# Batched graph network: attention, gated recurrent update, batch-normalised output layer

A Trainium2 kernel in raw Bass, and a series of changes to it. Each change is traced through the code, then its result is given.

Every engine runs its own program inside one `nc.Block()`, and semaphores alone order them. A first loop over the `B` batches builds a float16 high and low part of a 16 by 16 block matrix in `mat`, chunk by chunk: the tensor engine transposes and multiplies, the vector engine forms `a_sum_b` and `k_f32_b`, the scalar engine applies `Sigmoid` and writes the high part, and GpSimd writes the low part. A second loop runs the attention layer, the message and gated-update layer and the third layer for each batch, with five-slot rings `pos_b` and `neg_b` in `scr` holding the attention masks. Partial sums gather in the PSUM tensors `tp` and `acc`, and results pass through the scratch tensors `xs` and `vs`. A last loop reads those back four batches at a time and stores the output.

## The inputs

The reference program's inputs, by name, type and shape:

~~~text
x: float32 [8, 2048, 64]
adj: float32 [8, 2048, 2048]
L0_gnn_U: float32 [2048, 16]
L0_gnn_w_scale: float32 []
L1_gnn_W: float32 [64, 64]
L1_gnn_a: float32 [128, 1]
L2_gnn_W1: float32 [64, 64]
L2_gnn_b1: float32 [64]
L2_gnn_W2: float32 [64, 64]
L2_gnn_b2: float32 [64]
L2_gnn_W_ih: float32 [192, 64]
L2_gnn_b_ih: float32 [192]
L2_gnn_W_hh: float32 [192, 64]
L2_gnn_b_hh: float32 [192]
L3_gnn_gamma: float32 [64]
L3_gnn_beta: float32 [64]
L3_gnn_W: float32 [64, 64]
L3_gnn_b: float32 [64]
~~~

## The kernel

This version passes the check below. Parts that the changes do not touch are left out, as marked.

~~~python
from contextlib import ExitStack
import concourse.bass as bass
from concourse import mybir
ALU = mybir.AluOpType
ACT = mybir.ActivationFunctionType
AX = mybir.AxisListType.X
F32 = mybir.dt.float32
F16 = mybir.dt.float16
BF16 = mybir.dt.bfloat16
I32 = mybir.dt.int32
P = 128
CB = 4
MAT_SCALE = 1024.0
VEC_SCALE = 64.0
UNSCALE = 1.0 / (MAT_SCALE * VEC_SCALE)
ATT_SCALE = 1024.0
RING = 5
WARM = (68, 36, 10, 24)
FIN = 4
LEAD = 1
LATE = 3
STEEP = float(2 ** 40)
LN_EPS = 1e-5
BN_EPS = 1e-5
DEG_EPS = 1e-12
RSQRT_STEPS = 11
LN_STEPS = 6 + RSQRT_STEPS
U_SCALE = 16.0
W_SCALE = 256.0
class Chain:
    def __init__(self, eng, sem, base):
        self.eng, self.sem, self.base, self.n = eng, sem, base, 0
    def do(self, ins):
        ins.then_inc(self.sem, 1)
        self.n += 1
    def settle(self, back=0):
        self.eng.wait_ge(self.sem, self.base + (self.n - back))
    def link(self, ins):
        self.do(ins)
        self.settle()
def rsqrt(ch, eng, y, x, t):
    yi = y.bitcast(I32)
    ch.link(eng.tensor_scalar(t.bitcast(I32), x.bitcast(I32), 1, None, ALU.logical_shift_right))
    ch.link(eng.tensor_scalar(yi, t.bitcast(I32), -1.0, 1597463007.0, ALU.mult, ALU.add))
    for _ in range(3):
        ch.link(eng.scalar_tensor_tensor(out=t, in0=y, scalar=-0.5, in1=y, op0=ALU.mult, op1=ALU.mult))
        ch.link(eng.tensor_tensor(t, t, x, ALU.mult))
        ch.link(eng.scalar_tensor_tensor(out=y, in0=t, scalar=1.5, in1=y, op0=ALU.add, op1=ALU.mult))
def gnn_kernel(nc, x, adj, U, w_scale, L1W, L1a, W1, b1, W2, b2, W_ih, b_ih, W_hh, b_hh,
               gamma, beta, L3W, L3b, out, xs, vs):
    B, N, C = x.shape
    R = U.shape[1]
    NB = N // P
    NQ = NB // CB
    D = C + 1
    UK = 3 * R
    chunks = [(n, k) for n in range(NB) for k in range(n // CB + 1)]
    NCH = len(chunks)
# ... lines 59 to 61 left out
    NUP = sum(1 for c in off_diag if c > 0)
    UPS = ((NUP + 1) // 2, NUP // 2)
    TCH = NB * NQ
# ... lines 65 to 69 left out
    with ctx:
        def sb(name, shape, dt):
            return ctx.enter_context(nc.sbuf_tensor(name, shape, dt))
        def sem(name):
            return ctx.enter_context(nc.semaphore(name))
# ... lines 75 to 77 left out
        s1row = cols[:, 0, :, :].rearrange("p i c -> p (i c)")
        m1T = s1row
        h_att = s1row[:, 0:NB * C].rearrange("p (i c) -> p i c", c=C)
        h_sq = s1row[:, NB * C:2 * NB * C].rearrange("p (i c) -> p i c", c=C)
        c16 = cols[:, 1, :, :].rearrange("p i c -> p (i c)").bitcast(F16)
        hs = c16[:, 0:NB * P].rearrange("p (i c) -> p i c", c=P)
# ... lines 84 to 86 left out
        cat = sb("cat", [P, NB, 2 * C + 1], F32)
        h = cat[:, :, C:2 * C]
        h1 = cat[:, :, C:2 * C + 1]
        xt = sb("xt", [P, NB, C], F32)
        vec = sb("vec", [P, NB, 2 * D], F16)
        vec_d = sb("vec_d", [P, NB, 2 * D], F16)
        u_st = vec_d[:, :, :].rearrange("p i c -> p (i c)")[0:UK, 0:N]
        vout = vec_d[:, :, :].bitcast(F32)
        tmp = sb("tmp", [P, NB, D], F32)
        scr = sb("scr", [P, 6 * 512], F32)
        a_sum_b = scr[:, 0:1024].rearrange("p (s n) -> p s n", s=2)
        s_sig_b = scr[:, 1024:2048].rearrange("p (s n) -> p s n", s=2)
        k_f32_b = scr[:, 2048:3072].rearrange("p (s n) -> p s n", s=2)
        half = scr[:, :].bitcast(F16).rearrange("p (s n) -> p s n", n=512)
        pos_b, neg_b = half[:, 0:RING, :], half[:, RING:2 * RING, :]
        t_rz = scr[:, 0:512].rearrange("p (i c) -> p i c", i=CB)
        t_pre = scr[:, 512:768].rearrange("p (i c) -> p i c", i=CB)
        t_n = scr[:, 768:1024].rearrange("p (i c) -> p i c", i=CB)
        t_w = scr[:, 1024:1280].rearrange("p (i c) -> p i c", i=CB)
        msum = scr[:, 1280:1280 + CB * D].rearrange("p (i c) -> p i c", i=CB)
        catT = scr[:, 1600:1600 + CB * P]
        yred = sb("yred", [P, 2, 8 * D], F32)
        u_mv = yred[:, :, :].rearrange("p a c -> p (a c)").bitcast(F16)[0:UK, 0:N]
        nsum = yred[:, 0, :].rearrange("p (s c) -> p s c", c=D)
        nwt = yred[:, 1, :].rearrange("p (s c) -> p s c", c=D)
        yq = sb("yq", [P, CB, C], F32)
        rsum = sb("rsum", [P, NB, NQ], F32)
        st = sb("st", [P, 8, NB], F32)
        mean, var, deg, rstd, dinv, tn, dscale, sqd = (st[:, i, :] for i in range(8))
        var_deg, roots, root_tmp = (st[:, i:i + 2, :].rearrange("p t i -> p (t i)") for i in (1, 3, 5))
        coef = sb("coef", [P, 4, NB], F32)
# ... lines 118 to 165 left out
        tp = ctx.enter_context(nc.psum_tensor("tp", [P, 2, 512], F32))
        acc = [ctx.enter_context(nc.psum_tensor(f"acc{i}", [P, 3, 512], F32)) for i in range(2)]
        def t_bank(c, wide):
            return (tp[:, 0, :], tp[:, 1, :], acc[0][:, 2, :], acc[1][:, 2, :])[c % (4 if wide else 2)]
# ... lines 170 to 202 left out
        sq_done, v3_step = sem("sq_done"), sem("v3_step")
        coef_in, coef_done, bw_ready, bw_hi, b_ready, g1_done, g2_pool, g2_dve, pos_done, g_used = (sem(n) for n in (
            "coef_in", "coef_done", "bw_ready", "bw_hi", "b_ready", "g1_done", "g2_pool", "g2_dve", "pos_done", "g_used"))
        acc_done, acc_read, elu_in, elu_exp, m1_mm, m1_cp, m_mm, m_sum, v_hi, v_ready = (sem(n) for n in (
            "acc_done", "acc_read", "elu_in", "elu_exp", "m1_mm", "m1_cp", "m_mm", "m_sum", "v_hi", "v_ready"))
        msg_in, msg_done, cat_t, cat_cp, gate_mm, rz_done, pre_done, n_done, gru_done = (sem(n) for n in (
            "msg_in", "msg_done", "cat_t", "cat_cp", "gate_mm", "rz_done", "pre_done", "n_done", "gru_done"))
        x3_ready, m3_in, v3_done = sem("x3_ready"), sem("m3_in"), sem("v3_done")
        f_mm, f_vt, f_vtcp, f_out, f_relu, f_y, f_add = (sem(n) for n in (
            "f_mm", "f_vt", "f_vtcp", "f_out", "f_relu", "f_y", "f_add"))
        def known(b, k):
            return isinstance(b, int) and b * NCH + k <= 0
        def pool_g2(g):
            return g - g // 3
        POOL_G2 = pool_g2(TCH)
        PREP_AT = (8, 16, 24, 32, 38)
        HT_AT = 13
        block = ctx.enter_context(nc.Block())
        W_DMAS = 19
        SET_POOL, SET_IDENT, SET_WAT, SET_WA, SET_DVE = 10, 1, 16, 27, 29
        DEG_STEPS, V_STEPS = 3 + RSQRT_STEPS, 124
        F_SUMS, F_FOLD, F_ALL = 1, 21, 22
        @block.sync
        def _(sp):
            sp.dma_start(tmp[:, :, 0:R], U.rearrange("(i p) r -> p i r", p=P)).then_inc(w_in, 16)
            sp.dma_start(wsc[:, :], w_scale.partition_broadcast(P)).then_inc(w_in, 16)
            for o in (0, C):
                sp.dma_start(wa[o:o + C, 0:C], L1W).then_inc(w_in, 16)
                sp.dma_start(w1s[o:o + C, :], W1).then_inc(w_in, 16)
            for t in range(2):
                sp.dma_start(a12[:, t:t + 1], L1a[C * t:C * t + C, :]).then_inc(w_in, 16)
# ... lines 234 to 245 left out
            def load_step(b, n, first):
                s = n % 2
                if not (first and n < 2):
                    back = first_chunk[n - 1] if n >= 2 else first_chunk[NB - 1] - NCH if n == 0 else 0
                    sp.wait_ge(asum_done, b * NCH + back)
                sp.dma_start(rows[:, s, 0:(n + 1) * P], adj_rows[b, n, :, 0:(n + 1) * P]).then_inc(row_in[s], 16)
                if n > 0:
# ... lines 253 to 255 left out
            def load_residual(b):
                sp.dma_start(xt[:, :, :], xv[b]).then_inc(xr_in, 16)
            def store_x1(b):
                sp.wait_ge(x1_done, b * NQ + NQ)
                sp.dma_start(xs[b], xt[:, :, :]).then_inc(x1_out, 16)
                sp.wait_ge(x1_out, b * 16 + 16)
# ... lines 262 to 265 left out
            with sp.Fori(1, B) as b:
                for n in range(NB):
                    load_step(b, n, False)
                    if n == 1:
                        sp.wait_ge(v0_done, b)
                        sp.dma_start(h, xv[b]).then_inc(x0_in, 16)
                store_x1(b - 1)
                load_residual(b)
            def load_row(b, i, first):
                s = i % 2
                if first and i < 2:
                    sp.wait_ge(asum_done, B * NCH)
                else:
                    sp.wait_ge(a2t_done, b * TCH + NQ * (i - 1))
                sp.dma_start(rows[:, s, :], adj_rows[b, i]).then_inc(arow_in[s], 16)
            def store_x3(b):
                sp.wait_ge(gru_done, b * NQ + NQ)
                sp.dma_start(xs[b], xt[:, :, :]).then_inc(x3_out, 16)
            def store_v(b):
                sp.wait_ge(v3_done, b * NQ + NQ)
                sp.dma_start(vs[b], vout).then_inc(v3_out, 16)
# ... lines 287 to 306 left out
            def load_final(t, s):
                sp.dma_start(fin_v[s], vs[t * FIN + s]).then_inc(fin_in[s], 16)
                sp.dma_start(fin_x[s], xs[t * FIN + s]).then_inc(fin_in[s], 16)
            def store_final(t, s):
                sp.wait_ge(f_add, t * (FIN * NQ) + (s + 1) * NQ)
                sp.dma_start(outv[t * FIN + s], fin_x[s]).then_inc(fin_out[s], 16)
# ... lines 313 to 325 left out
        USES = NB // 2
        def row_landed(eng, b, n):
            eng.wait_ge(row_in[n % 2], b * (16 * USES) + 16 * (n // 2 + 1))
        def col_landed(eng, b, n):
            uses, use = (USES - 1, n // 2) if n % 2 == 0 else (USES, n // 2 + 1)
            eng.wait_ge(col_in[n % 2], b * (16 * uses) + 16 * use)
        @block.tensor
        def _(pe):
# ... lines 334 to 348 left out
            def k_step(b, n, late, beside=None):
                for k in range(n // CB + 1):
# ... lines 351 to 356 left out
                    if not known(b, ck - 1):
                        pe.wait_ge(asum_done, b * NCH + (ck - 1))
                        pe.wait_ge(sig_done, b * NCH + (ck - 1))
                    for m in range(m0, m1):
                        src = cols[:, n % 2, m, :] if m < n else rows[:, n % 2, n * P:(n + 1) * P]
# ... lines 362 to 370 left out
            def upper(b, ck):
                n, k = chunks[ck]
                off, u = off_diag[ck], up_index[ck]
                if off <= 0:
                    return
                pe.wait_ge(klo_done, b * NCH + (ck + 1))
                if u == 0:
                    if not known(b, 0):
# ... lines 379 to 390 left out
            def finish_k(b, late):
                while late:
                    upper(b, late.pop(0))
                pe.matmul(deg_ps, zeros16[:, :], zeros16[:, 0:NB], start=False, stop=True,
                          skip_group_check=True).then_inc(deg_done, 1)
            def y_block(b, i, part=None):
                if part is not None and part > 0:
                    pass
                elif i == 0:
                    pe.wait_ge(v0_done, b + 1)
                    for o in range(2):
                        pe.wait_ge(kup_done[o], b * UPS[o] + UPS[o])
# ... lines 403 to 410 left out
                if part in (None, NQ - 1):
                    ins.then_inc(y_done, 1)
            late = []
            for n in range(NB):
# ... lines 415 to 417 left out
                def products(ck):
                    for i in range(NB):
                        if ck == min(first_chunk[i] + LEAD - 1, NCH - 1):
                            y_block(b - 1, i)
# ... lines 422 to 440 left out
            def vec_part(a, o, i, js):
                for j in js:
                    pe.matmul(a[:, o:o + 2 * D], mat[:, j, i, 0, :], vec[:, j, :],
                              start=(j == 0), stop=False, skip_group_check=True)
                    ins = pe.matmul(a[:, o:o + D], mat[:, j, i, 1, :], vec[:, j, 0:D],
                                    start=False, stop=(j == NB - 1), skip_group_check=True)
                return ins
            def h_transposed(b, layer):
                use = b * 2 + (layer - 1)
                for half in range(2):
                    pe.wait_ge(hs_lo, use * 2 + (half + 1))
                    for i in range(8):
                        ins = pe.transpose(hT_ps[layer - 1][half][:, i * P:(i + 1) * P], hs[:, 8 * half + i, :], ident16[:, :])
                    ins.then_inc(ht_t, 1)
            def stay_warm(bank, n):
                for _ in range(n):
                    pe.matmul(bank, zeros16[:, :], hT[:, 0:512], start=True, stop=True)
            def split_product(dst, hT_part, w_hi, w_lo, h_stationary):
                for part, w, rows_ in ((0, w_hi, P), (1, w_lo, C)):
                    a, v = (hT_part, w) if h_stationary else (w, hT_part)
                    ins = pe.matmul(dst, a[0:rows_], v[0:rows_], start=(part == 0), stop=(part == 1))
                return ins
# ... lines 463 to 537 left out
            def cat_transposed(b, q):
                pe.wait_ge(msg_done, b * NQ + (q + 1))
                for i in range(CB):
                    ins = pe.transpose(tp[:, q % 2, i * P:(i + 1) * P], cat[:, CB * q + i, 0:2 * C], ident[:, :])
                ins.then_inc(cat_t, 1)
            def gates(b, q):
                pe.wait_ge(cat_cp, b * NQ + (q + 1))
                if q >= 1:
                    pe.wait_ge(pre_done, b * NQ + q)
                for i in range(CB):
                    g = gate_ps[i // 2][:, i % 2, :]
                    pe.matmul(g, catT[:, i * P:(i + 1) * P], wcat[:, :], start=True, stop=False)
                    ins = pe.matmul(g, ones16[0:C, :], bias2[:, :], start=False, stop=True)
                ins.then_inc(gate_mm, 1)
            def layer3(b, follow):
# ... lines 553 to 555 left out
                def block_part(i, k):
                    q = i // CB
                    if q >= 2 and i % CB == 0 and k == 0:
                        pe.wait_ge(acc_read, b * (3 * NQ) + 2 * NQ + (q - 1))
                    ins = vec_part(acc[q % 2][:, (i % CB) // 2, :], (i % 2) * 2 * D, i, range(CB * k, CB * k + CB))
                    if i % CB == CB - 1 and k == NQ - 1:
                        ins.then_inc(acc_done, 1)
                for k in range(NQ):
                    block_part(0, k)
                for i in range(NB):
# ... lines 566 to 570 left out
                    elif i + 1 < NB:
                        for k in range(NQ):
                            block_part(i + 1, k)
            pe.wait_ge(sig_done, B * NCH)
            h_transposed(0, 1)
            with pe.Fori(0, B - 1) as b:
# ... lines 577 to 583 left out
            pe.matmul(tp[0:C, 0, 0:1], bn_sum[:, 0, :], onesf[:, 0:1], start=True, stop=True)
            pe.matmul(tp[0:C, 0, 1:2], bn_sum[:, 1, :], onesf[:, 0:1], start=True, stop=True).then_inc(f_mm, 1)
            pe.wait_ge(f_step, F_FOLD)
            pe.wait_ge(w3_in, 32)
            pe.wait_ge(e_set, 2)
            pe.matmul(tp[0:D, 1, 0:C], fold, w3s, start=True, stop=False)
            pe.matmul(tp[0:D, 1, 0:C], e_last, b3row, start=False, stop=True).then_inc(f_mm, 1)
            pe.wait_ge(f_step, F_ALL)
            def final_transposed(t, c):
                s, q = c // NQ, c % NQ
                if q == 0:
                    pe.wait_ge(fin_in[s], t * 32 + 32)
                for i in range(CB):
                    ins = pe.transpose(tp[0:D, c % 2, i * P:(i + 1) * P], fin_v[s][:, CB * q + i, :], ident[:, :])
                ins.then_inc(f_vt, 1)
            stay_warm(acc[0][:, 0, :], WARM[3])
            with pe.Fori(0, B // FIN) as t:
                final_transposed(t, 0)
                for c in range(FIN * NQ):
                    if c + 1 < FIN * NQ:
                        final_transposed(t, c + 1)
                    pe.wait_ge(f_vtcp, t * (FIN * NQ) + (c + 1))
                    if c >= 2:
                        pe.wait_ge(f_y, t * (FIN * NQ) + (c - 1))
                    for i in range(CB):
                        ins = pe.matmul(acc[c % 2][:, 0, i * C:(i + 1) * C], fin_vt[c % 2][0:D, i * P:(i + 1) * P],
                                        wfin, start=True, stop=True)
                    ins.then_inc(f_out, 1)
                pe.wait_ge(f_y, t * (FIN * NQ) + FIN * NQ)
        @block.scalar
        def _(act):
            def k_sig(b, ck):
                w = (min(CB, chunks[ck][0] + 1 - CB * chunks[ck][1])) * P
                act.wait_ge(slog_done, b * NCH + (ck + 1))
                if not known(b, ck - 1):
                    act.wait_ge(kf_done, b * NCH + (ck - 1))
                act.activation(s_sig_b[:, ck % 2, 0:w], s_ps[:, ck % 2, 0:w], ACT.Sigmoid,
                               scale=1.0 / (U_SCALE * U_SCALE)).then_inc(sig_done, 1)
            def k_hi(b, ck):
                n, k = chunks[ck]
                m0, m1 = CB * k, min(CB * k + CB, n + 1)
                act.wait_ge(kf_done, b * NCH + (ck + 1))
                if not isinstance(b, int):
                    act.wait_ge(y_done, (b - 1) * NB + (n + 1))
                act.activation(mat[:, n, m0:m1, 0, :],
                               k_f32_b[:, ck % 2, 0:(m1 - m0) * P].rearrange("p (i c) -> p i c", c=P),
                               ACT.Copy).then_inc(khi_done, 1)
            def k_up(b, ck):
                n, k = chunks[ck]
                off, u = off_diag[ck], up_index[ck]
                if off <= 0 or u % 2 == 1:
                    return
                act.wait_ge(kup_t, b * NUP + (u + 1))
                act.activation(mat[:, CB * k:CB * k + off, n, :, :],
                               k_ps[u % 2][:, 0:off * 2 * P].rearrange("p (m s c) -> p m s c", s=2, c=P),
                               ACT.Copy).then_inc(kup_done[0], 1)
            def k_batch(b):
                for ck in range(NCH + LATE + 1):
                    if ck < NCH:
                        k_sig(b, ck)
                    if ck >= LATE + 1:
                        k_up(b, ck - LATE - 1)
                    if 1 <= ck <= NCH:
                        k_hi(b, ck - 1)
                act.wait_ge(dh_done, b + 1)
                act.activation(vec[:, :, 0:C], tmp[:, :, 0:C], ACT.Copy, scale=VEC_SCALE).then_inc(v0_hi, 1)
            k_batch(0)
            with act.Fori(1, B) as b:
                k_batch(b)
            def a_hi(b, c, wide):
                i, k = c // NQ, c % NQ
                act.wait_ge(a2t_done, b * TCH + (c + 1))
                act.activation(mat[:, CB * k:CB * k + CB, i, 0, :],
                               t_bank(c, wide).rearrange("p (j c) -> p j c", c=P), ACT.Copy,
                               scale=MAT_SCALE).then_inc(ahi_done, 1)
            for c in range(TCH):
                a_hi(0, c, False)
            def h_parts(b, layer, half):
                src, ready = (h_att, hatt_ready) if layer == 1 else (h, h_ready)
                act.wait_ge(ready, b * 2 + (half + 1))
                s = slice(8 * half, 8 * half + 8)
                act.activation(hs[:, s, 0:C], src[:, s, :], ACT.Copy).then_inc(hs_hi, 1)
            def h_copy(b, layer):
                for half in range(2):
                    act.wait_ge(ht_t, (b * 2 + (layer - 1)) * 2 + (half + 1))
                    act.activation(hT[:, half * 8 * P:(half + 1) * 8 * P], hT_ps[layer - 1][half], ACT.Copy).then_inc(ht_cp, 1)
            def layer1(b):
                for c in range(NQ):
                    act.wait_ge(s1_mm, b * NQ + (c + 1))
                    act.activation(s1row[:, c * 512:(c + 1) * 512], s1_ps[c], ACT.Copy,
                                   scale=1.0 / W_SCALE).then_inc(s1_cp, 1)
                act.wait_ge(coef_in, b + 1)
                act.activation(coef[:, :, :], coef[:, :, :], ACT.Exp, scale=1.0 / W_SCALE).then_inc(coef_done, 1)
                for half in range(2):
                    for t in range(2):
                        act.wait_ge(bw_ready, b * 4 + (2 * half + t + 1))
                        if half == 0 and t == 1:
                            act.wait_ge(v3_out, b * 16 + 16)
                        act.activation((vec, vec_d)[t][:, 8 * half:8 * half + 8, 0:D], tmp[:, 8 * t:8 * t + 8, :],
                                       ACT.Copy).then_inc(bw_hi, 1)
                for g in range(TCH):
                    q, j = g // NB, g % NB
                    if g >= RING:
                        act.wait_ge(g_used, b * TCH + (g - RING + 1))
                    act.activation(pos_b[:, g % RING, :], s1row[:, q * 512:(q + 1) * 512], ACT.Sigmoid,
                                   bias=s2st[:, j:j + 1], scale=STEEP).then_inc(pos_done, 1)
                    if q >= 1 and j == 5:
                        elu(b, q - 1)
                elu(b, NQ - 1)
            def elu(b, q):
                act.wait_ge(elu_in, b * NQ + (q + 1))
                act.activation(t_elu, t_elu, ACT.Exp).then_inc(elu_exp, 1)
            def layer2(b):
                for half in range(2):
                    h_parts(b, 2, half)
                h_copy(b, 2)
                for c in range(NQ):
                    act.wait_ge(m1_mm, b * NQ + (c + 1))
                    src = acc[0][0:C, c, :] if c < 2 else acc[1][0:C, 0, :] if c == 2 else tp[0:C, 0, :]
                    act.activation(m1T[0:C, c * 512:(c + 1) * 512], src, ACT.Relu, bias=b1s[:, 0:1],
                                   scale=1.0 / W_SCALE).then_inc(m1_cp, 1)
                for half in range(2):
                    s = slice(8 * half, 8 * half + 8)
                    act.wait_ge(m_sum, b * 2 + (half + 1))
                    act.activation(vec[:, s, 0:C], tmp[:, s, 0:C], ACT.Relu, scale=VEC_SCALE).then_inc(v_hi, 1)
                def gate_copies(q):
                    act.wait_ge(cat_t, b * NQ + (q + 1))
                    if q >= 1:
                        act.wait_ge(gate_mm, b * NQ + q)
                    act.activation(catT, tp[:, q % 2, :], ACT.Copy).then_inc(cat_cp, 1)
                    act.wait_ge(gate_mm, b * NQ + (q + 1))
                    if q >= 1:
# ... lines 716 to 719 left out
                def n_gate(q):
                    act.wait_ge(pre_done, b * NQ + (q + 1))
                    act.activation(t_n, t_pre, ACT.Tanh).then_inc(n_done, 1)
                for q in range(NQ):
# ... lines 724 to 726 left out
                    act.activation(cat[:, CB * q:CB * q + CB, 0:C], msum[:, :, 0:C], ACT.Relu,
                                   scale=UNSCALE).then_inc(msg_done, 1)
                    if q >= 1:
                        n_gate(q - 1)
                gate_copies(NQ - 1)
                n_gate(NQ - 1)
            def layer3(b, follow):
                for half in range(2):
                    s = slice(8 * half, 8 * half + 8)
                    act.wait_ge(m3_in, b * 2 + (half + 1))
                    act.activation(vec[:, s, 0:D], tmp[:, s, :], ACT.Copy, scale=VEC_SCALE).then_inc(v_hi, 1)
                if follow:
                    for c in range(TCH):
# ... lines 740 to 755 left out
            def final_copy(t, c):
                act.wait_ge(f_vt, t * (FIN * NQ) + (c + 1))
                act.activation(fin_vt[c % 2][0:D, :], tp[0:D, c % 2, :], ACT.Copy).then_inc(f_vtcp, 1)
            with act.Fori(0, B // FIN) as t:
                final_copy(t, 0)
                for c in range(FIN * NQ):
# ... lines 762 to 764 left out
                    if c >= 2:
                        act.wait_ge(f_y, t * (FIN * NQ) + (c - 1))
                    act.activation(fin_r[c % 2], acc[c % 2][:, 0, 0:CB * C], ACT.Relu, scale=0.99).then_inc(f_relu, 1)
        @block.gpsimd
        def _(pool):
# ... lines 770 to 782 left out
            with pool.Fori(0, B) as b:
                for ck, (n, k) in enumerate(chunks):
                    m0, m1 = CB * k, min(CB * k + CB, n + 1)
                    pool.wait_ge(khi_done, b * NCH + (ck + 1))
                    pool.tensor_tensor(mat[:, n, m0:m1, 1, :],
                                       k_f32_b[:, ck % 2, 0:(m1 - m0) * P].rearrange("p (i c) -> p i c", c=P),
                                       mat[:, n, m0:m1, 0, :], ALU.subtract).then_inc(klo_done, 1)
            with pool.Fori(0, B) as b:
                for g in range(TCH):
                    if g % 3 < 2:
                        pool.wait_ge(g1_done, b * TCH + (g + 1))
                        pool.tensor_tensor(neg_b[:, g % RING, :], neg_b[:, g % RING, :], pos_b[:, g % RING, :],
                                           ALU.subtract).then_inc(g2_pool, 1)
                pool.wait_ge(x3_ready, b * 2 + 2)
                pool.tensor_tensor(h_sq, h, h, ALU.mult).then_inc(sq_done, 1)
# ... lines 798 to 808 left out
        def _(dve):
# ... lines 810 to 820 left out
            def scaled(dst, ready, blocks):
                s = slice(*blocks)
                wide = [P, blocks[1] - blocks[0], C]
                dve.scalar_tensor_tensor(out=dst[:, s, :], in0=tmp[:, s, 0:C], scalar=0.0,
                                         in1=rstd[:, s].unsqueeze(2).to_broadcast(wide),
                                         op0=ALU.max, op1=ALU.mult).then_inc(ready, 1)
            def layer_norm(ch, src, dst, ready, blocks=(0, NB)):
                s = slice(*blocks)
                centred(ch, src, dst, blocks)
                rsqrt(ch, dve, rstd[:, s], var[:, s], tn[:, s])
                scaled(dst, ready, blocks)
# ... lines 832 to 873 left out
            def k_sum(b, ck):
                n, k = chunks[ck]
                w = min(CB, n + 1 - CB * k) * P
                if k == 0:
                    row_landed(dve, b, n)
                dve.wait_ge(at_done, b * NCH + (ck + 1))
                if not known(b, ck - 1):
                    dve.wait_ge(kf_done, b * NCH + (ck - 1))
                dve.tensor_tensor(a_sum_b[:, ck % 2, 0:w], rows[:, n % 2, CB * k * P:CB * k * P + w],
                                  tp[:, ck % 2, 0:w], ALU.add).then_inc(asum_done, 1)
            def k_mul(b, ck):
                n, k = chunks[ck]
                w = min(CB, n + 1 - CB * k) * P
                dve.wait_ge(sig_done, b * NCH + (ck + 1))
                dve.wait_ge(asum_done, b * NCH + (ck + 1))
                if not known(b, ck - 1):
                    dve.wait_ge(klo_done, b * NCH + (ck - 1))
                dve.scalar_tensor_tensor(out=k_f32_b[:, ck % 2, 0:w], in0=a_sum_b[:, ck % 2, 0:w],
                                         scalar=0.5 * MAT_SCALE, in1=s_sig_b[:, ck % 2, 0:w], op0=ALU.mult,
                                         op1=ALU.mult, accum_out=rsum[:, n, k:k + 1]).then_inc(kf_done, 1)
            def k_up(b, ck):
                n, k = chunks[ck]
                off, u = off_diag[ck], up_index[ck]
                if off <= 0 or u % 2 == 0:
                    return
                dve.wait_ge(kup_t, b * NUP + (u + 1))
                dve.tensor_copy(mat[:, CB * k:CB * k + off, n, :, :],
                                k_ps[u % 2][:, 0:off * 2 * P].rearrange("p (m s c) -> p m s c", s=2, c=P)) \
                    .then_inc(kup_done[1], 1)
            def y_post(b, q):
                dve.wait_ge(y_done, b * NB + CB * (q + 1))
                if q == 0:
                    dve.wait_ge(xr_in, b * 16 + 16)
# ... lines 907 to 916 left out
            def k_batch(b, last):
                ln = Chain(dve, ln0_step, b * (6 + LN_STEPS))
                for ck in range(NCH + LATE + 1):
                    n = chunks[ck][0] if ck < NCH else NB
                    if last is not None and n % CB == 0 and n > 0 and (ck == NCH or n < NB and chunks[ck][1] == 0):
                        y_post(last, n // CB - 1)
                    if ck < NCH:
                        k_sum(b, ck)
                    if 1 <= ck <= NCH:
                        k_mul(b, ck - 1)
                    if ck >= LATE + 1:
                        k_up(b, ck - LATE - 1)
                    if ck < NCH and chunks[ck][1] == 0:
                        if n == 9:
                            dve.wait_ge(x0_in, b * 16 + 16)
                            centred(ln, h, h, (0, 8))
                        if n == 10:
                            centred(ln, h, h, (8, NB))
                        if n == 11:
                            rsqrt(ln, dve, rstd, var, tn)
                        if n == 12:
                            scaled(h, h0_ready, (0, 8))
                            scaled(h, h0_ready, (8, NB))
                assert ln.n == 6 + LN_STEPS, ln.n
                ch = Chain(dve, deg_step, b * DEG_STEPS)
                dve.wait_ge(kf_done, b * NCH + NCH)
                ch.link(dve.tensor_reduce(deg, rsum[:, :, :], AX, ALU.add))
                dve.wait_ge(deg_done, b + 1)
                dve.tensor_tensor(deg, deg, deg_ps, ALU.add).then_inc(deg_read, 1)
                dve.wait_ge(deg_read, b + 1)
                dve.wait_ge(h0_ready, b * 2 + 2)
                ch.link(dve.tensor_scalar(deg, deg, 1.0 / MAT_SCALE, DEG_EPS, ALU.mult, ALU.max))
                rsqrt(ch, dve, dinv, deg, tn)
                ch.do(dve.tensor_scalar(dscale, dinv, wsc[:, 0:1], UNSCALE, ALU.mult, ALU.mult))
                dve.tensor_tensor(tmp[:, :, 0:C], h, dinv.unsqueeze(2).to_broadcast([P, NB, C]),
                                  ALU.mult).then_inc(dh_done, 1)
                dve.wait_ge(v0_hi, b + 1)
                dve.scalar_tensor_tensor(out=vec[:, :, C:2 * C], in0=tmp[:, :, 0:C], scalar=VEC_SCALE,
                                         in1=vec[:, :, 0:C], op0=ALU.mult, op1=ALU.subtract).then_inc(v0_done, 1)
                assert ch.n == DEG_STEPS, ch.n
            k_batch(0, None)
            with dve.Fori(1, B) as b:
                k_batch(b, b - 1)
            def a_lo(b, c, wide):
                i, k = c // NQ, c % NQ
                dve.wait_ge(ahi_done, b * TCH + (c + 1))
                dve.scalar_tensor_tensor(out=mat[:, CB * k:CB * k + CB, i, 1, :],
                                         in0=t_bank(c, wide).rearrange("p (j c) -> p j c", c=P), scalar=MAT_SCALE,
                                         in1=mat[:, CB * k:CB * k + CB, i, 0, :], op0=ALU.mult,
                                         op1=ALU.subtract).then_inc(alo_done, 1)
            for c in range(TCH):
                if c % (NQ * CB) == NQ * (CB - 1):
                    y_post(B - 1, c // (NQ * CB))
                a_lo(0, c, False)
            def wide(v, q=None):
                if q is None:
                    return v.unsqueeze(2).to_broadcast([P, NB, C])
                return v[:, CB * q:CB * q + CB].unsqueeze(2).to_broadcast([P, CB, C])
            def low_part(b, layer, half):
                src = h_att if layer == 1 else h
                s = slice(8 * half, 8 * half + 8)
                dve.wait_ge(hs_hi, (b * 2 + (layer - 1)) * 2 + (half + 1))
                dve.tensor_tensor(hs[:, s, C:2 * C], src[:, s, :], hs[:, s, 0:C], ALU.subtract).then_inc(hs_lo, 1)
            def prepare(b, part, ch):
                if part == 0:
# ... lines 982 to 993 left out
            def layer1(b, ch):
# ... lines 995 to 1013 left out
                for half in range(2):
                    s = slice(8 * half, 8 * half + 8)
                    for t in range(2):
# ... lines 1017 to 1019 left out
                        ins = dve.tensor_tensor(part[:, :, 0:C], wh_ps[:, s, :],
                                                w.unsqueeze(2).to_broadcast([P, 8, C]), ALU.mult)
                        if half == 1 and t == 1:
                            ins.then_inc(wh_read, 1)
                        dve.tensor_scalar(part[:, :, C:D], w.unsqueeze(2), W_SCALE, None, ALU.mult).then_inc(bw_ready, 1)
                    for t in range(2):
                        v = (vec, vec_d)[t]
                        dve.wait_ge(bw_hi, b * 4 + (2 * half + t + 1))
                        ins = dve.tensor_tensor(v[:, s, D:2 * D], tmp[:, 8 * t:8 * t + 8, :], v[:, s, 0:D], ALU.subtract)
                    ins.then_inc(b_ready, 1)
                dve.wait_ge(s1_cp, b * NQ + NQ)
                def neighbours(g):
                    q, j = g // NB, g % NB
                    if g >= RING:
                        dve.wait_ge(g_used, b * TCH + (g - RING + 1))
                    dve.tensor_scalar(neg_b[:, g % RING, :].rearrange("p (i c) -> p i c", c=P),
                                      mat[:, j, CB * q:CB * q + CB, 0, :], 0.0, None, ALU.is_gt).then_inc(nb_done, 1)
                def positive(g):
                    dve.wait_ge(nb_done, b * TCH + (g + 1))
                    dve.wait_ge(pos_done, b * TCH + (g + 1))
                    dve.tensor_tensor(pos_b[:, g % RING, :], neg_b[:, g % RING, :], pos_b[:, g % RING, :],
                                      ALU.mult).then_inc(g1_done, 1)
                def negative(g):
                    if g % 3 == 2:
                        dve.wait_ge(g1_done, b * TCH + (g + 1))
                        dve.tensor_tensor(neg_b[:, g % RING, :], neg_b[:, g % RING, :], pos_b[:, g % RING, :],
                                          ALU.subtract).then_inc(g2_dve, 1)
                def post(q):
                    a = acc[q % 2]
                    dve.wait_ge(acc_done, b * (3 * NQ) + (q + 1))
                    for bank in range(3):
                        k = min(3, 2 * CB - 3 * bank)
                        ins = dve.tensor_reduce(nsum[:, 3 * bank:3 * bank + k, :],
                                                a[:, bank, 0:k * 2 * D].rearrange("p (i s c) -> p i c s", s=2, c=D),
                                                AX, ALU.add)
                    ins.then_inc(acc_read, 1)
                    dve.wait_ge(acc_read, b * (3 * NQ) + (q + 1))
                    for t in range(2):
                        ch.do(dve.tensor_tensor(nwt[:, CB * t:CB * t + CB, :], nsum[:, CB * t:CB * t + CB, :],
                                                coef[:, t, CB * q:CB * q + CB].unsqueeze(2).to_broadcast([P, CB, D]),
                                                ALU.mult))
                    ch.settle()
# ... lines 1062 to 1064 left out
                    ch.link(dve.tensor_tensor(yq[:, :, :], nsum[:, 0:CB, 0:C],
                                              den.unsqueeze(2).to_broadcast([P, CB, C]), ALU.mult))
                    dve.tensor_scalar(t_elu, yq[:, :, :], 0.0, None, ALU.min).then_inc(elu_in, 1)
                    return q
                def post_end(q):
                    dve.wait_ge(elu_exp, b * NQ + (q + 1))
                    ch.link(dve.scalar_tensor_tensor(out=yq[:, :, :], in0=yq[:, :, :], scalar=0.0, in1=t_elu,
                                                     op0=ALU.max, op1=ALU.add))
                    x_q = xt[:, CB * q:CB * q + CB, :]
                    ch.link(dve.scalar_tensor_tensor(out=x_q, in0=yq[:, :, :], scalar=-1.0, in1=x_q,
                                                     op0=ALU.add, op1=ALU.add))
# ... lines 1076 to 1089 left out
            def values(b, ch, half):
                s = slice(8 * half, 8 * half + 8)
                ch.do(dve.tensor_tensor(tmp[:, s, 0:C], h[:, s, :], dinv[:, s].unsqueeze(2).to_broadcast([P, 8, C]),
                                        ALU.mult))
                dve.tensor_copy(tmp[:, s, C:D], dinv[:, s].unsqueeze(2)).then_inc(m3_in, 1)
            def layer2(b, ch):
                centred(ch, xt, h, (8, NB))
# ... lines 1097 to 1108 left out
                for half in range(2):
# ... lines 1110 to 1112 left out
                    dve.tensor_tensor(vec[:, s, D:D + C], tmp[:, s, 0:C], vec[:, s, 0:C],
                                      ALU.subtract).then_inc(v_ready, 1)
                def message(q):
                    dve.wait_ge(acc_done, b * (3 * NQ) + NQ + (q + 1))
# ... lines 1117 to 1138 left out
                def gru_end(q):
                    hq, xq = h[:, CB * q:CB * q + CB, :], xt[:, CB * q:CB * q + CB, :]
                    dve.wait_ge(n_done, b * NQ + (q + 1))
                    ch.link(dve.tensor_tensor(t_w, hq, t_n, ALU.subtract))
                    ch.link(dve.scalar_tensor_tensor(out=t_w, in0=t_rz[:, :, C:2 * C], scalar=1.0, in1=t_w,
                                                     op0=ALU.add, op1=ALU.mult))
                    ch.link(dve.scalar_tensor_tensor(out=t_w, in0=t_w, scalar=0.5, in1=t_n, op0=ALU.mult, op1=ALU.add))
                    dve.tensor_tensor(xq, xq, t_w, ALU.add).then_inc(gru_done, 1)
# ... lines 1147 to 1162 left out
            def layer3(b, ch, follow):
                def values_low(half):
                    s = slice(8 * half, 8 * half + 8)
                    dve.wait_ge(v_hi, b * 4 + 2 + (half + 1))
                    dve.scalar_tensor_tensor(out=vec[:, s, D:2 * D], in0=tmp[:, s, :], scalar=VEC_SCALE,
                                             in1=vec[:, s, 0:D], op0=ALU.mult, op1=ALU.subtract).then_inc(v_ready, 1)
                layer_norm(ch, xt, h, x3_ready, (8, NB))
                dve.wait_ge(x3_ready, b * 2 + 2)
# ... lines 1171 to 1180 left out
                def post(q):
                    dve.wait_ge(acc_done, b * (3 * NQ) + 2 * NQ + (q + 1))
                    if q >= 1:
                        dve.wait_ge(v3_done, b * NQ + q)
                    for k in range(2):
                        ins = dve.tensor_reduce(msum[:, 2 * k:2 * k + 2, :],
                                                acc[q % 2][:, k, 0:4 * D].rearrange("p (i s c) -> p i c s", s=2, c=D),
                                                AX, ALU.add)
                    ins.then_inc(acc_read, 1)
# ... lines 1190 to 1200 left out
            def layers(b, follow):
                ch = Chain(dve, v_step, b * V_STEPS)
                layer1(b, ch)
                layer2(b, ch)
                layer3(b, ch, follow)
                assert ch.n == V_STEPS, ch.n
# ... lines 1207 to 1243 left out
_INS = ['x', 'adj', 'L0_gnn_U', 'L0_gnn_w_scale', 'L1_gnn_W', 'L1_gnn_a', 'L2_gnn_W1', 'L2_gnn_b1', 'L2_gnn_W2',
        'L2_gnn_b2', 'L2_gnn_W_ih', 'L2_gnn_b_ih', 'L2_gnn_W_hh', 'L2_gnn_b_hh', 'L3_gnn_gamma', 'L3_gnn_beta',
        'L3_gnn_W', 'L3_gnn_b']
def kernel(**inputs):
# ... lines 1248 to 1253 left out
    for name in _INS:
        a = _np.ascontiguousarray(inputs[name])
        arrays[f"in_{name}_dram"] = a
        args.append(nc.dram_tensor(f"in_{name}_dram", a.shape, _mybir.dt.from_np(a.dtype), kind="ExternalInput").ap())
    b, n, c = inputs["x"].shape
    out = nc.dram_tensor("out_0_dram", (b, n, c), _mybir.dt.float32, kind="ExternalOutput").ap()
    xs = nc.dram_tensor("x_scratch", (b, P, n // P, c), _mybir.dt.float32, kind="Internal").ap()
    vs = nc.dram_tensor("v_scratch", (b, P, n // P, c + 1), _mybir.dt.float32, kind="Internal").ap()
# ... lines 1262 to 1265 left out
~~~

## The check

Each version is built for the chip and then run in the instruction-level simulator with its race detector on. The run must end, and the outputs must be finite and agree with the reference within bounds. A version can fail by a data race (a PSUM bank conflict among them), a semaphore race, a deadlock, NaN or inf, wrong values, a read of memory that it has not written, or a refusal by the build. The simulator fills memory that was never written with NaN and refuses most reads of bytes that still belong to an earlier tile.

## Change 1, to the kernel above

This one passes the check and is taken as given; later changes start from it.

~~~diff
--- before.py
+++ after.py
@@ -15,7 +15,7 @@
 UNSCALE = 1.0 / (MAT_SCALE * VEC_SCALE)
 ATT_SCALE = 1024.0
 RING = 5
-WARM = (68, 36, 10, 24)
+WARM = (68, 48, 10, 12)
 FIN = 4
 LEAD = 1
 LATE = 3
@@ -99,6 +99,7 @@
         k_f32_b = scr[:, 2048:3072].rearrange("p (s n) -> p s n", s=2)
         half = scr[:, :].bitcast(F16).rearrange("p (s n) -> p s n", n=512)
         pos_b, neg_b = half[:, 0:RING, :], half[:, RING:2 * RING, :]
+        large_b = scr[:, :].bitcast(BF16).rearrange("p (s n) -> p s n", n=512)[:, 0:RING, :]
         t_rz = scr[:, 0:512].rearrange("p (i c) -> p i c", i=CB)
         t_pre = scr[:, 512:768].rearrange("p (i c) -> p i c", i=CB)
         t_n = scr[:, 768:1024].rearrange("p (i c) -> p i c", i=CB)
@@ -215,7 +216,7 @@
         def pool_g2(g):
             return g - g // 3
         POOL_G2 = pool_g2(TCH)
-        PREP_AT = (8, 16, 24, 32, 38)
+        PREP_AT = (6, 12, 20, 28, 34)
         HT_AT = 13
         block = ctx.enter_context(nc.Block())
         W_DMAS = 19
@@ -645,8 +646,10 @@
                         k_up(b, ck - LATE - 1)
                     if 1 <= ck <= NCH:
                         k_hi(b, ck - 1)
-                act.wait_ge(dh_done, b + 1)
-                act.activation(vec[:, :, 0:C], tmp[:, :, 0:C], ACT.Copy, scale=VEC_SCALE).then_inc(v0_hi, 1)
+                for half in range(2):
+                    s = slice(8 * half, 8 * half + 8)
+                    act.wait_ge(dh_done, b * 2 + (half + 1))
+                    act.activation(vec[:, s, 0:C], tmp[:, s, 0:C], ACT.Copy, scale=VEC_SCALE).then_inc(v0_hi, 1)
             k_batch(0)
             with act.Fori(1, B) as b:
                 k_batch(b)
@@ -685,7 +688,7 @@
                     q, j = g // NB, g % NB
                     if g >= RING:
                         act.wait_ge(g_used, b * TCH + (g - RING + 1))
-                    act.activation(pos_b[:, g % RING, :], s1row[:, q * 512:(q + 1) * 512], ACT.Sigmoid,
+                    act.activation(large_b[:, g % RING, :], s1row[:, q * 512:(q + 1) * 512], ACT.Relu,
                                    bias=s2st[:, j:j + 1], scale=STEEP).then_inc(pos_done, 1)
                     if q >= 1 and j == 5:
                         elu(b, q - 1)
@@ -948,11 +951,15 @@
                 ch.link(dve.tensor_scalar(deg, deg, 1.0 / MAT_SCALE, DEG_EPS, ALU.mult, ALU.max))
                 rsqrt(ch, dve, dinv, deg, tn)
                 ch.do(dve.tensor_scalar(dscale, dinv, wsc[:, 0:1], UNSCALE, ALU.mult, ALU.mult))
-                dve.tensor_tensor(tmp[:, :, 0:C], h, dinv.unsqueeze(2).to_broadcast([P, NB, C]),
-                                  ALU.mult).then_inc(dh_done, 1)
-                dve.wait_ge(v0_hi, b + 1)
-                dve.scalar_tensor_tensor(out=vec[:, :, C:2 * C], in0=tmp[:, :, 0:C], scalar=VEC_SCALE,
-                                         in1=vec[:, :, 0:C], op0=ALU.mult, op1=ALU.subtract).then_inc(v0_done, 1)
+                for s in (slice(0, 8), slice(8, NB)):
+                    dve.tensor_tensor(tmp[:, s, 0:C], h[:, s, :], dinv[:, s].unsqueeze(2).to_broadcast([P, 8, C]),
+                                      ALU.mult).then_inc(dh_done, 1)
+                for half in range(2):
+                    s = slice(8 * half, 8 * half + 8)
+                    dve.wait_ge(v0_hi, b * 2 + (half + 1))
+                    ins = dve.scalar_tensor_tensor(out=vec[:, s, C:2 * C], in0=tmp[:, s, 0:C], scalar=VEC_SCALE,
+                                                   in1=vec[:, s, 0:C], op0=ALU.mult, op1=ALU.subtract)
+                ins.then_inc(v0_done, 1)
                 assert ch.n == DEG_STEPS, ch.n
             k_batch(0, None)
             with dve.Fori(1, B) as b:
@@ -1037,8 +1044,8 @@
                 def positive(g):
                     dve.wait_ge(nb_done, b * TCH + (g + 1))
                     dve.wait_ge(pos_done, b * TCH + (g + 1))
-                    dve.tensor_tensor(pos_b[:, g % RING, :], neg_b[:, g % RING, :], pos_b[:, g % RING, :],
-                                      ALU.mult).then_inc(g1_done, 1)
+                    dve.tensor_tensor(pos_b[:, g % RING, :], neg_b[:, g % RING, :], large_b[:, g % RING, :],
+                                      ALU.min).then_inc(g1_done, 1)
                 def negative(g):
                     if g % 3 == 2:
                         dve.wait_ge(g1_done, b * TCH + (g + 1))
~~~

## Change 2, on top of change 1

~~~diff
--- before.py
+++ after.py
@@ -99,7 +99,6 @@
         k_f32_b = scr[:, 2048:3072].rearrange("p (s n) -> p s n", s=2)
         half = scr[:, :].bitcast(F16).rearrange("p (s n) -> p s n", n=512)
         pos_b, neg_b = half[:, 0:RING, :], half[:, RING:2 * RING, :]
-        large_b = scr[:, :].bitcast(BF16).rearrange("p (s n) -> p s n", n=512)[:, 0:RING, :]
         t_rz = scr[:, 0:512].rearrange("p (i c) -> p i c", i=CB)
         t_pre = scr[:, 512:768].rearrange("p (i c) -> p i c", i=CB)
         t_n = scr[:, 768:1024].rearrange("p (i c) -> p i c", i=CB)
@@ -688,7 +687,7 @@
                     q, j = g // NB, g % NB
                     if g >= RING:
                         act.wait_ge(g_used, b * TCH + (g - RING + 1))
-                    act.activation(large_b[:, g % RING, :], s1row[:, q * 512:(q + 1) * 512], ACT.Relu,
+                    act.activation(pos_b[:, g % RING, :], s1row[:, q * 512:(q + 1) * 512], ACT.Relu,
                                    bias=s2st[:, j:j + 1], scale=STEEP).then_inc(pos_done, 1)
                     if q >= 1 and j == 5:
                         elu(b, q - 1)
@@ -1044,7 +1043,7 @@
                 def positive(g):
                     dve.wait_ge(nb_done, b * TCH + (g + 1))
                     dve.wait_ge(pos_done, b * TCH + (g + 1))
-                    dve.tensor_tensor(pos_b[:, g % RING, :], neg_b[:, g % RING, :], large_b[:, g % RING, :],
+                    dve.tensor_tensor(pos_b[:, g % RING, :], neg_b[:, g % RING, :], pos_b[:, g % RING, :],
                                       ALU.min).then_inc(g1_done, 1)
                 def negative(g):
                     if g % 3 == 2:
~~~

The change removes the bfloat16 view `large_b`, so that the steep `Relu` writes the float16 view `pos_b` and `positive` reads `pos_b`. Two things are to be checked: whether the `Relu` result scaled by `STEEP` stays finite in the float16 of `pos_b`, and whether `ALU.min` of `neg_b` and `pos_b` yields the exact 0/1 mask that the subtraction into `neg_b` needs.

`STEEP` is 2^40, about 1.1e12, and `pos_b` is a slice of `half`, a float16 view of `scr`. The largest finite float16 is 65,504. Divided by 2^40 that is about 6.0e-8, so any logit above 6.0e-8 leaves the `Relu` as a value with no finite float16. The copies into `s1row` divide by `W_SCALE` and leave projections of ordinary size, far above that limit. The bounded `Sigmoid` stayed within 1; the unbounded `Relu` fills the positive entries of the slot with infinity.

`positive` waits on `pos_done` and then takes `pos_b[:, g % RING, :]` as its second input, so the vector engine reads those infinities out of `scr` at the first group, g = 0. By arithmetic the minimum of 0 and infinity is 0 and that of 1 and infinity is 1, so the mask and the subtraction into `neg_b` would be exact. What is broken is the simulator's rule against inf, not the mask, and the read in `positive` breaks it before `ALU.min` replaces the bytes.

Verdict: it produces NaN or inf.

Result: the version produced NaN or inf.

~~~text
NonfiniteError: scr has 48647 nonfinite elements, 74.22943115234375%
~~~

## Change 3, on top of change 1

~~~diff
--- before.py
+++ after.py
@@ -688,7 +688,7 @@
                     q, j = g // NB, g % NB
                     if g >= RING:
                         act.wait_ge(g_used, b * TCH + (g - RING + 1))
-                    act.activation(large_b[:, g % RING, :], s1row[:, q * 512:(q + 1) * 512], ACT.Relu,
+                    act.activation(pos_b[:, g % RING, :], s1row[:, q * 512:(q + 1) * 512], ACT.Relu,
                                    bias=s2st[:, j:j + 1], scale=STEEP).then_inc(pos_done, 1)
                     if q >= 1 and j == 5:
                         elu(b, q - 1)
~~~

The change makes the steep `Relu` write through the float16 view `pos_b`, while `positive` still reads the same bytes through the bfloat16 view `large_b`. Two things are to be checked: whether the `Relu` result scaled by `STEEP` is finite in the float16 of `pos_b`, and whether each stored pattern, read as bfloat16, is zero or at least 1 as `ALU.min` requires.

The `Relu` result is 2^40 times a logit, and the float16 of `pos_b` ends at 65,504, so most positive entries are stored as the infinity pattern 0x7C00. The next reader of the slot is `positive`, after `pos_done`, and it reads through `large_b`. The printed float16 readers, the GpSimd subtraction and `negative`, wait on `g1_done`, which rises only once `ALU.min` has overwritten the slot. No printed instruction takes the infinity as a float16.

As bfloat16, 0x7C00 has exponent field 248 and mantissa 0, which is 2^121 and finite. Float16 patterns of positive values grow with the value, and 0x3F80, which is 1.875, reads as bfloat16 1.0. A stored 16 is 0x4C00 and reads as 2^25. Everything from 1.875 up to infinity therefore reads as at least 1, and 0 reads as 0. Between 0 and 1.875 a fraction can remain, a range in which an exact `Sigmoid` was no 0 or 1 either. `ALU.min` with the 0 or 1 of `neg_b` leaves the mask.

Verdict: it passes the check.

Result: the version passed the check.

## Change 4, on top of change 1

~~~diff
--- before.py
+++ after.py
@@ -1044,7 +1044,7 @@
                 def positive(g):
                     dve.wait_ge(nb_done, b * TCH + (g + 1))
                     dve.wait_ge(pos_done, b * TCH + (g + 1))
-                    dve.tensor_tensor(pos_b[:, g % RING, :], neg_b[:, g % RING, :], large_b[:, g % RING, :],
+                    dve.tensor_tensor(pos_b[:, g % RING, :], neg_b[:, g % RING, :], pos_b[:, g % RING, :],
                                       ALU.min).then_inc(g1_done, 1)
                 def negative(g):
                     if g % 3 == 2:
~~~

The change makes `positive` read its second input through the float16 view `pos_b`, while the steep `Relu` still writes those bytes through the bfloat16 view `large_b`. Two things are to be checked: whether every positive bfloat16 pattern that the `Relu` stores reads as a finite float16 of at least 1, and whether `ALU.min` with `neg_b` then leaves the exact 0/1 mask in `pos_b`.

The `Relu` stores z, 2^40 times `s1row` plus the bias, as bfloat16 through `large_b`. The same two bytes read through `pos_b` have a five-bit exponent. A float16 is non-finite only from pattern 0x7C00 up, and as bfloat16 that pattern is 2^121, so z would need a logit near 2^81. A float16 is at least 1 from 0x3C00 up, and as bfloat16 that is 2^-7. A logit of 1 gives z = 2^40, pattern 0x5380, which reads as 60. Every stored z from 2^-7 up to, but not including, 2^121 thus reads as a finite number of at least 1.

`neg_b` holds the 0 or 1 of `ALU.is_gt`. A z that is not positive is stored as 0 and reads as 0, so `ALU.min` gives 0; every z of at least 2^-7 gives `neg_b` itself. Only z between 0 and 2^-7 could leave a fraction, where a `Sigmoid` is near 0.5 and no mask value. `positive` writes `pos_b` as float16, and `negative` and GpSimd, waiting on `g1_done`, read 0 or 1 and subtract exactly.

Verdict: it passes the check.

Result: the version passed the check.
